# A change to a kernel

A Trainium2 kernel in raw Bass. Each change is traced through the code before it is run; then its result is given, and at the end why.

## The kernel

This version passes the check below. Parts that the changes do not touch are left out, as marked.

~~~python
import concourse.bass as bass
from concourse import mybir
from contextlib import ExitStack
F32 = mybir.dt.float32
I32 = mybir.dt.int32
BF16 = mybir.dt.bfloat16
ALU = mybir.AluOpType
ACT = mybir.ActivationFunctionType
AXX = mybir.AxisListType.X
class Chain:
    def __init__(self, eng, sem):
        self.eng, self.sem, self.n, self.passed = eng, sem, 0, 0
    def mark(self, ins):
        ins.then_inc(self.sem, 1)
        self.n += 1
        return self.n
    def need(self, n):
        self.eng.wait_ge(self.sem, self.passed + n)
        self.eng.nop(nofuse=True)
    def step(self, ins):
        self.need(self.mark(ins))
def wait(eng, sem, value):
    if isinstance(value, int) and value <= 0:
        return
    eng.wait_ge(sem, value)
    eng.nop(nofuse=True)
LAG = 5
A_STEPS, B_STEPS = 62, 26
def over_groups(eng, groups, body, chain=None, per_pass=0):
    pairs = (groups - LAG) // 2
    assert LAG + 2 * pairs == groups
# ... lines 32 to 44 left out
def gnn(nc, x, src, dst, edge_attr, edge_w, edge_w2, W, b, deg_coeff, coeff_param, scale_param,
        We1, be1, We2, be2, Wn1, bn1, Wn2, bn2, out):
    N, F = x.shape
    E, EF = edge_attr.shape
    P = 128
    T = -(-E // P)
    G = 4
    GROUPS = T // G
    assert T == GROUPS * G
    FULL = E // T
    REST = E - FULL * T
    assert FULL == P - 1
    R = 8
    CH = P * R
    CHUNKS = 2 * GROUPS
    B_STEP = -(-(N - CH - GROUPS * CH) // (GROUPS - 1))
    B0 = N - CH - (GROUPS - 1) * B_STEP
    assert B0 <= GROUPS * CH and B_STEP <= CH
    EPS_LN, EPS_SIM = 1e-5, 1e-8
    SPLIT, LOW = 65023.5, 255.5
    PAD_KEY = N + P - 1
    SKIP = 1 << 20
    C = 2 * P
    assert P * C >= T * P and T < C and T * P <= 1 << 15 and PAD_KEY < 2 * 65024
    FILLER = float(2.0 ** 127)
    META = EF + 2
    ZR = -(-(N + 2 * P) // (GROUPS * P)) * P
    sums = nc.dram_tensor("prop_sums", [GROUPS * ZR, F], F32, kind="Internal").ap()
    prop = nc.dram_tensor("prop_sorted", [T * P, F], F32, kind="Internal").ap()
    meta = nc.dram_tensor("edge_rows", [T * P, META], F32, kind="Internal").ap()
    ctx = ExitStack()
    with ctx:
        def sb(name, shape, dt=F32):
            return ctx.enter_context(nc.sbuf_tensor(name, shape, dt))
        def ps(name):
            return ctx.enter_context(nc.psum_tensor(name, [P, 512], F32))
        def sem(name):
            return ctx.enter_context(nc.semaphore(name))
        ident = sb("ident", [P, P])
        lane = sb("lane", [P, 1], I32)
        edge_no = sb("edge_no", [P, T], I32)
        bits = sb("bits", [P, 7], I32)
        signs = sb("signs", [P, 7])
        turn = sb("turn", [P, 8])
# ... lines 89 to 103 left out
        PARTS = (0, 32, 64)
# ... lines 105 to 113 left out
        bn1_col = sb("bn1_col", [P, 1])
        par = sb("par", [P, 6])
        par_work = sb("par_work", [P, 8])
        warm = sb("warm", [1, 1])
        cs = sb("cs", [P, 3])
        src_i = sb("src_i", [P, T], I32)
        dst_i = sb("dst_i", [P, T], I32)
        key = sb("key", [P, T + 1])
        key_next = sb("key_next", [P, T])
        key_prev = sb("key_prev", [P, T])
        more = sb("more", [P, T])
        link = sb("link", [P, T])
        last = sb("last", [P, T])
        src_at = sb("src_at", [P, T], I32)
        edge_at = sb("edge_at", [P, T], I32)
        sum_at = sb("sum_at", [P, T], I32)
        out_at = sb("out_at", [P, T], I32)
        edge = sb("edge", [P, T, META])
        y_all = sb("y_all", [P, T, 2 * F])
        y_flat = y_all[:, :, :].rearrange("p t f -> p (t f)")
        stage = y_all[:, 0:9, :]
        AT = 9 * 2 * F
        edge_st = y_flat[:, AT:AT + T * META].rearrange("p (t w) -> p t w", w=META)
        AT += T * META
        ZW = ZR // P * F
        zero = y_flat[:, AT:AT + ZW]
        ZERO_TILE = AT // (2 * F)
        AT += ZW
        order = [y_flat[:, AT + C * k:AT + C * (k + 1)] for k in range(2)]
        AT += 2 * C
        src_f, dst_f, ew, ew2, tmp_a, tmp_b, base, low, sgn = (
            y_flat[:, AT + C * k:AT + C * k + T] for k in range(9))
        AT += 9 * C
        val, tag, flip = (y_flat[:, AT + C * k:AT + C * k + T + 1] for k in range(3))
        AT += 3 * C
        assert AT <= T * 2 * F
        xg = [sb(f"xg{q}", [P, G, 2 * F]) for q in range(2)]
        xt = [sb(f"xt{q}", [P, G * P]) for q in range(2)]
# ... lines 152 to 163 left out
        NE = 3 * G
# ... lines 165 to 178 left out
        x1e = sqd[:, :].rearrange("p (g f) -> p g f", g=G)
        ht = x1d[0][0:F, :]
        mt = x1d[1][0:F, :]
        mores = [x1t[0:F, :], hd[0:F, :]]
        efg = vd[0][:, 0:P]
        eft = vd[1][:, 0:P]
        sqo = sqv[:, 0:G * F]
        p_t, p_x, p_w, p_z, p_s, p_d, p_e, p_o = (ps(n) for n in
                                                  ("p_t", "p_x", "p_w", "p_z", "p_s", "p_d", "p_e", "p_o"))
        pads_set = sem("pads_set"); zero_set = sem("zero_set"); consts_set = sem("consts_set")
        src_in = sem("src_in"); edges_in = sem("edges_in"); params_in = sem("params_in")
        rows_in = sem("rows_in"); weights_in = sem("weights_in"); ef_in = sem("ef_in")
        sums_zero = sem("sums_zero"); edge_st_set = sem("edge_st_set"); meta_out = sem("meta_out")
        wt_ps = sem("wt_ps"); wt_set = sem("wt_set"); weights_set = sem("weights_set")
        exps = sem("exps"); exp_in = sem("exp_in")
        order_set = sem("order_set"); order_ps = sem("order_ps"); order_read = sem("order_read")
        key_set = sem("key_set"); prev_set = sem("prev_set"); shifts_in = sem("shifts_in")
        at_set = sem("at_set"); flags_set = sem("flags_set")
        dve_chain = sem("dve_chain"); pool_chain = sem("pool_chain")
# ... lines 198 to 216 left out
        def live(i):
            return not isinstance(i, int) or 0 <= i < GROUPS
        def alive(d):
            return not isinstance(d, int) or 0 <= d < CHUNKS
        def least(a, b):
            return min(a, b) if isinstance(a, int) else a
        def grp(i):
            return bass.ds(i * G, G)
        def back(i):
            return bass.ds(i * -G + (GROUPS - 1) * G, G)
        def per_edge(a):
            return a[0:FULL * T].rearrange("(p t) -> p t", t=T), a[FULL * T:E].rearrange("(a t) -> a t", a=1)
        def row(a, n=P):
            return a.rearrange("(a f) -> a f", a=1).to_broadcast([n, a.shape[0]])
        def chunk(a, r0):
            return a[bass.ds(r0, CH), :].rearrange("(p r) f -> p (r f)", r=R)
        def chunk_no(i, half, lag):
            return i * 2 + (half - lag)
        def chunk_row(i, half, lag):
            odd = (half - lag) % 2
            k = i + (half - lag - odd) // 2
            return k * B_STEP + B0 if odd else k * CH
        def flipped(a):
            n = a.shape[-1]
            assert a.ap[-1][0] == 1
            return bass.AP(a.tensor, a.offset + (n - 1), list(a.ap[:-1]) + [[-1, n]])
        N_ROWS, N_WEIGHT = 8, 14
        block = ctx.enter_context(nc.Block())
        @block.sync
        def _(sp):
            zeroed = []
            def zero_sums(pieces):
                for _ in range(min(pieces, GROUPS - len(zeroed))):
                    c = len(zeroed)
                    sp.dma_start(sums[c * ZR:(c + 1) * ZR, :].rearrange("(p r) f -> p (r f)", p=P), zero)\
                        .then_inc(sums_zero, 16)
                    zeroed.append(c)
            sp.wait_ge(pads_set, 1)
            whole, rest = per_edge(src)
            sp.dma_start(src_i[0:FULL, :], whole).then_inc(src_in, 16)
            sp.dma_start(src_i[FULL:P, 0:REST], rest).then_inc(src_in, 16)
            sp.wait_ge(pads_set, 2)
            for a, t in ((dst, dst_i[:, :]), (edge_w, ew), (edge_w2, ew2)):
                whole, rest = per_edge(a)
                sp.dma_start(t[0:FULL, :], whole).then_inc(edges_in, 16)
                sp.dma_start(t[FULL:P, 0:REST], rest).then_inc(edges_in, 16)
            sp.dma_start(par[:, 0:3], row(coeff_param)).then_inc(params_in, 16)
            sp.dma_start(par[:, 3:4], row(scale_param)).then_inc(params_in, 16)
            sp.dma_start(par[:, 4:6], row(deg_coeff)).then_inc(params_in, 16)
            sp.wait_ge(zero_set, 1)
            sp.dma_start(edge_st[0:FULL, :, 0:EF], edge_attr[0:FULL * T, :].rearrange("(p t) f -> p t f", t=T))\
              .then_inc(ef_in, 16)
            sp.dma_start(edge_st[FULL:P, 0:REST, 0:EF], edge_attr[FULL * T:E, :].rearrange("(a t) f -> a t f", a=1))\
              .then_inc(ef_in, 16)
            rows = [(w2x[0:F, :], W), (w2x[F:P, :], W),
                    (brow[:, :], row(b)), (bn2_row[:, :], row(bn2)),
                    (be1_col[:, :], be1.rearrange("(f a) -> f a", a=1)),
                    (be2_col[:, :], be2.rearrange("(f a) -> f a", a=1)),
                    (bn1_col[0:F, :], bn1.rearrange("(f a) -> f a", a=1)),
                    (bn1_col[F:P, :], bn1.rearrange("(f a) -> f a", a=1))]
            assert len(rows) == N_ROWS
            for to, of in rows:
                sp.dma_start(to, of).then_inc(rows_in, 16)
            loads = [(stage[0:F, 0, 0:F], We1[:, F:P]), (stage[0:F, 0, F:P], We1[:, 0:F])]
            loads += [(stage[0:F, 1 + j, EF * j:EF * (j + 1)], We1[:, P:P + EF]) for j in range(G)]
            loads += [(stage[0:F, 5, 0:F], We2), (stage[0:F, 6, 0:F], Wn1[:, F:P]), (stage[0:F, 6, F:P], Wn1[:, 0:F]),
                      (stage[0:F, 7, 0:F], Wn1[:, 0:F]), (stage[F:P, 7, F:P], Wn1[:, 0:F]),
                      (stage[0:F, 8, 0:F], Wn2), (stage[F:P, 8, F:P], Wn2)]
            loads += [(stage[F:P, 5, 0:F], We2)]
            assert len(loads) == N_WEIGHT
            for to, of in loads:
                sp.dma_start(to, of).then_inc(weights_in, 16)
            zero_sums(20)
            sp.wait_ge(edge_st_set, 2)
            sp.wait_ge(ef_in, 32)
            sp.dma_start(meta.rearrange("(p t) w -> p (t w)", t=T), edge_st.rearrange("p t w -> p (t w)"))\
              .then_inc(meta_out, 16)
            zero_sums(GROUPS)
            sp.wait_ge(key_set, 1)
            sp.wait_ge(prev_set, 1)
            sp.dma_start(key_next[0:P - 1, :], key[1:P, 0:T]).then_inc(shifts_in, 16)
            sp.dma_start(key_next[P - 1:P, :], key[0:1, 1:T + 1]).then_inc(shifts_in, 16)
            sp.dma_start(key_prev[1:P, :], key[0:P - 1, 0:T]).then_inc(shifts_in, 16)
            sp.dma_start(key_prev[0:1, 1:T], key[P - 1:P, 0:T - 1]).then_inc(shifts_in, 16)
            def body_a(i, q, h):
                for half in range(2):
                    d = chunk_no(i, half, 0)
                    if alive(d):
                        wait(sp, xd_t, d)
                        sp.dma_start(xd[:, :], chunk(x, chunk_row(i, half, 0))).then_inc(xd_in, 16)
                if live(i - 2):
                    wait(sp, a_sum, i - 2 + 1)
                    sp.dma_start(prop[bass.ds((i - 2) * (G * P), G * P), :].rearrange("(g p) f -> p g f", p=P),
                                 sm[q][:, :, :]).then_inc(a_lin[q], 16)
            def body_b(i, q, h):
                if live(i):
                    wait(sp, b_pl_ps, i - 1)
                    sp.dma_start(pl[q][:, :, 0:F],
                                 prop[bass.ds(i * -(G * P) + (GROUPS - 1) * (G * P), G * P), :]
                                 .rearrange("(g p) f -> p g f", p=P)).then_inc(b_pl[q], 16)
# ... lines 317 to 319 left out
            sp.wait_ge(xdt_set, CHUNKS)
            sp.wait_ge(zd_ps, CHUNKS)
            over_groups(sp, GROUPS, body_b)
            sp.wait_ge(od_out, 16 * CHUNKS)
        @block.gpsimd
        def _(pool):
            ch = Chain(pool, pool_chain)
            nc.gpsimd.iota(edge_no[:, :], pattern=[[1, T]], base=0, channel_multiplier=T)
            nc.gpsimd.iota(lane[:, :], pattern=[[0, 1]], base=0, channel_multiplier=1).then_inc(consts_set, 1)
            ch.step(nc.gpsimd.memset(ident[:, :], 0.0))
            nc.gpsimd.affine_select(out=ident[:, :], in_=ident[:, :], compare_op=ALU.not_equal, fill=1.0,
                                    base=0, pattern=[[-1, P]], channel_multiplier=1).then_inc(consts_set, 1)
            def gather(to, table, index, done):
                nc.gpsimd.indirect_dma_start(to, None, table, bass.IndirectOffsetOnAxis(ap=index, axis=0))\
                    .then_inc(done, 16)
            def scatter(table, index, of, done):
                nc.gpsimd.indirect_dma_start(table, bass.IndirectOffsetOnAxis(ap=index, axis=0), of, None,
                                             bounds_check=N - 1, oob_is_err=False).then_inc(done, 16)
            def tiles(i):
                return range(i * G, (i + 1) * G)
            def dst_at(t):
                return edge[:, t, EF + 1:EF + 2].bitcast(I32)
            def edges(i):
                for t in tiles(i):
                    gather(edge[:, t, :], meta, edge_at[:, t:t + 1], a_edge[i % 2])
            pool.wait_ge(at_set, 1)
            pool.wait_ge(meta_out, 16)
            edges(0)
            edges(1)
            for i in range(GROUPS + 3):
                q = i % 2
                if i < GROUPS:
                    wait(pool, a_edge[q], (i // 2 + 1) * (16 * G))
                    wait(pool, a_xt_ps, i - 1)
                    for j, t in enumerate(tiles(i)):
                        gather(xg[q][:, j, F:2 * F], x, src_at[:, t:t + 1], a_xg[q])
# ... lines 356 to 358 left out
                if i == 2:
                    pool.wait_ge(sums_zero, 16 * GROUPS)
                    pool.wait_ge(flags_set, 1)
                if i >= 3:
                    wait(pool, a_sum, i - 3 + 1)
                    for j, t in enumerate(tiles(i - 3)):
                        scatter(sums, sum_at[:, t:t + 1], sm[1 - q][:, j, :], a_acc[1 - q])
            pool.wait_ge(a_acc[0], 16 * G * ((GROUPS + 1) // 2))
            pool.wait_ge(a_acc[1], 16 * G * (GROUPS // 2))
            for i in range(GROUPS + 3):
                q = i % 2
                if i < GROUPS:
                    wait(pool, b_v, i - 1)
                    for j, t in enumerate(tiles(GROUPS - 1 - i)):
                        gather(xg[q][:, j, 0:F], sums, dst_at(t), b_pg[q])
                if i == 2:
                    pool.wait_ge(od_out, 16 * CHUNKS)
                if i >= 3:
                    wait(pool, b_out, i - 3 + 1)
                    for j, t in enumerate(tiles(GROUPS - 1 - (i - 3))):
                        scatter(out, out_at[:, t:t + 1], sm[1 - q][:, j, :], b_sct[1 - q])
            pool.wait_ge(b_sct[0], 16 * G * ((GROUPS + 1) // 2))
            pool.wait_ge(b_sct[1], 16 * G * (GROUPS // 2))
        @block.tensor
        def _(pe):
            mm, tr = nc.tensor.matmul, nc.tensor.transpose
            pe.wait_ge(consts_set, 2)
            for n in range(2 * 8 + 1):
                pe.wait_ge(order_set, 2 * n + 2)
                tr(p_d[:, 0:P], order[0][:, 0:P], ident[:, :])
                tr(p_d[:, P:C], order[0][:, P:C], ident[:, :]).then_inc(order_ps, 1)
                if n == 1:
                    pe.wait_ge(weights_in, 16 * N_WEIGHT)
                    for k in range(9):
                        w_last = tr((p_w, p_z, p_s)[k // 4][:, (k % 4) * P:(k % 4 + 1) * P], stage[:, k, :],
                                    ident[:, :])
                    w_last.then_inc(wt_ps, 1)
            pe.wait_ge(weights_set, 1)
            pe.wait_ge(wt_set, 1)
            pe.wait_ge(order_read, 1)
            def rows_in_psum(p, kind, n):
                mm(p[:, 0:n * F], ones_b[:, :], rows8[:, kind, 0:n, :].rearrange("a r f -> a (r f)"),
                   start=True, stop=False)
            def with_row(p, left, right, kind):
                rows_in_psum(p, kind, R)
                for k in range(4):
                    s = slice(k * P, (k + 1) * P)
                    last_mm = mm(p[:, s], left[:, s], right, start=False, stop=k == 3)
                return last_mm
            def dense_in(i, half):
                d = chunk_no(i, half, 0)
                if alive(d):
                    wait(pe, xd_in, d * 16 + 16)
                    wait(pe, xdt_set, d)
                    for k in range(4):
                        last_mm = tr(p_d[:, k * P:(k + 1) * P], xd[:, k * P:(k + 1) * P], ident[:, :])
                    last_mm.then_inc(xd_t, 1)
            def dense_z(i, half):
                d = chunk_no(i, half, 1)
                if alive(d):
                    wait(pe, xdt_set, d + 1)
                    wait(pe, x1d_set, d)
                    with_row(p_e, xdt, z_w[:, :], ROW_Z).then_inc(zd_ps, 1)
            def dense_t(i, half):
                d = chunk_no(i, half, 3)
                if alive(d):
                    wait(pe, x1d_set, d + 1)
                    wait(pe, x1t_set, d)
                    of = x1d[(half - 3) % 2]
                    for k in range(4):
                        last_mm = tr(p_x[:, k * P:(k + 1) * P], of[:, k * P:(k + 1) * P], ident[:, :])
                    last_mm.then_inc(x1d_t, 1)
            def dense_h(i, half):
                d = chunk_no(i, half, 3)
                if alive(d):
                    wait(pe, x1t_set, d + 1)
                    wait(pe, hd_set, d)
                    mm(p_t[:, :], wt[:, 7, :], x1t[:, :], start=True, stop=True).then_inc(hd_ps, 1)
            def dense_o(i, half):
                d = chunk_no(i, half, 3)
                if alive(d):
                    wait(pe, hd_set, d + 1)
                    wait(pe, vd_set, d)
                    with_row(p_o, hd, n2_w[:, :], ROW_N2).then_inc(od_ps, 1)
            def body_a(i, q, h):
                if live(i):
                    wait(pe, a_xg[q], (h + 1) * (32 * G))
                    wait(pe, a_xt, i)
                    wait(pe, hd_set, chunk_no(i, 1, 4))
                    for j in range(G):
                        last_mm = tr(p_t[:, j * P:(j + 1) * P], xg[q][:, j, :], ident[:, :])
                    last_mm.then_inc(a_xt_ps, 1)
                if alive(chunk_no(i, 0, 3)):
                    wait(pe, a_run, least(i - 1, GROUPS))
                    wait(pe, a_links, least(i - 1, GROUPS))
                dense_t(i, 0)
                dense_in(i, 0)
                if alive(chunk_no(i, 0, 3)):
                    wait(pe, a_xt, least(i + 1, GROUPS))
                dense_h(i, 0)
                if live(i):
                    wait(pe, a_xt, i + 1)
                    wait(pe, a_dot, i * G)
                    wait(pe, a_y, i)
                    wait(pe, a_whc, i)
                    wait(pe, a_sum, i - 2)
                    rows_in_psum(p_w, ROW_WH, R)
                    for j in range(G):
                        mm(p_w[:, j * P:(j + 1) * P], xt[0][:, j * P:(j + 1) * P], wh_w[:, :], start=False,
                           stop=j == G - 1)
                    rows_in_psum(p_s, ROW_C, G)
                    for j in range(G):
                        last_mm = mm(p_s[:, j * F:(j + 1) * F], xt[0][:, j * P:(j + 1) * P], wc_w[:, :], start=False,
                                     stop=j == G - 1)
                    last_mm.then_inc(a_wh_ps, 1)
                    with_row(p_z, xt[0], z_w[:, :], ROW_Z).then_inc(a_wh_ps, 1)
                if isinstance(i, int) and i == 0:
                    pe.wait_ge(weights_set, 2)
                dense_z(i, 0)
                dense_o(i, 0)
                dense_t(i, 1)
                dense_in(i, 1)
                if alive(chunk_no(i, 1, 3)):
                    wait(pe, a_xt, least(i + 1, GROUPS))
                dense_h(i, 1)
                if live(i - 2):
                    wait(pe, a_run, i - 2 + 1)
                    wait(pe, a_whc, least(i + 1, GROUPS))
                    for j in range(G):
                        last_mm = tr(p_s[:, (G + j) * F:(G + j + 1) * F], run[q][:, j * P:(j + 1) * P],
                                     ident[0:F, 0:F])
                    last_mm.then_inc(a_sum_ps, 1)
                if live(i - 1):
                    wait(pe, a_msg, i - 1 + 1)
                    wait(pe, a_link, i - 1 + 1)
                    if alive(chunk_no(i, 1, 3)):
                        wait(pe, x1t_set, chunk_no(i, 1, 3) + 1)
                    for j in range(G):
                        last_mm = tr(p_x[:, j * P:(j + 1) * P], msgl[:, j, :], ident[:, :])
                    last_mm.then_inc(a_msg_ps, 1)
                dense_z(i, 1)
                dense_o(i, 1)
# ... lines 501 to 551 left out
        def _(act):
            A = nc.scalar.activation
            act.wait_ge(exp_in, 1)
            A(par_work[:, 0:4], par_work[:, 0:4], ACT.Exp)
            A(tmp_a, tmp_a, ACT.Exp).then_inc(exps, 1)
            act.wait_ge(exps, 1)
            A(par_work[:, 3:4], par_work[:, 3:4], ACT.Ln, bias=1.0)
            A(tmp_a, tmp_a, ACT.Ln, bias=1.0).then_inc(exps, 1)
            act.wait_ge(exps, 2)
            A(warm[:, :], par_work[0:1, 3:4], ACT.Silu)
            act.wait_ge(edges_in, 96)
            nc.scalar.copy(edge_st[:, :, EF + 1].bitcast(I32), dst_i[:, :]).then_inc(edge_st_set, 1)
            act.wait_ge(wt_ps, 1)
            nc.scalar.copy(wt[:, 0:4, :].rearrange("p k f -> p (k f)"), p_w[:, :])
            nc.scalar.copy(wt[:, 4:8, :].rearrange("p k f -> p (k f)"), p_z[:, :])
            nc.scalar.copy(wt[:, 8, :], p_s[:, 0:P]).then_inc(wt_set, 1)
            def dense_xt(i, half):
                d = chunk_no(i, half, 0)
                if alive(d):
                    wait(act, xd_t, d + 1)
                    wait(act, zd_ps, d)
                    nc.scalar.copy(xdt[:, :], p_d[:, :]).then_inc(xdt_set, 1)
            def dense_sq(i, half):
                d = chunk_no(i, half, 1)
                if alive(d):
                    wait(act, zd_ps, d + 1)
                    wait(act, var1_set, d)
                    A(sqd[:, :], p_e[:, :], ACT.Square).then_inc(sqd_set, 1)
            def dense_x1t(i, half):
                d = chunk_no(i, half, 3)
                if alive(d):
                    wait(act, x1d_t, d + 1)
                    wait(act, hd_ps, d)
                    nc.scalar.copy(x1t[:, :], p_x[:, :]).then_inc(x1t_set, 1)
            def dense_silu(i, half):
                d = chunk_no(i, half, 3)
                if alive(d):
                    wait(act, hd_ps, d + 1)
                    wait(act, od_ps, d)
                    A(hd[:, :], p_t[:, :], ACT.Silu, bias=bn1_col[:, :]).then_inc(hd_set, 1)
            def dense_sqv(i, half):
                d = chunk_no(i, half, 4)
                if alive(d):
                    wait(act, vd_set, d + 1)
                    wait(act, var2_set, d)
                    A(sqv[:, :], vd[(half - 4) % 2][:, :], ACT.Square).then_inc(sqv_set, 1)
            def store(i, half):
                d = chunk_no(i, half, 5)
                if alive(d):
                    wait(act, od_set, d + 1)
                    wait(act, od_out, d * 16)
                    act.dma_start(chunk(out, chunk_row(i, half, 5)), od[:, :]).then_inc(od_out, 16)
            act.wait_ge(flags_set, 1)
            act.wait_ge(meta_out, 16)
            def body_a(i, q, h):
                if live(i):
                    wait(act, a_xt_ps, i + 1)
                    wait(act, a_wh_ps, i * 2)
                    nc.scalar.copy(xt[0][:, :], p_t[:, :]).then_inc(a_xt, 1)
                dense_x1t(i, 0)
                if live(i - 1):
                    wait(act, a_msg_ps, i - 1)
                    nc.scalar.copy(msgl[:, :, F:2 * F],
                                   link[:, grp(i - 1)].unsqueeze(2).to_broadcast([P, G, F])).then_inc(a_link, 1)
                dense_silu(i, 0)
                if live(i):
                    wait(act, a_wh_ps, i * 2 + 1)
                    wait(act, a_n2, i)
                    A(sq[:, :, :], p_w[:, :].rearrange("p (g f) -> p g f", g=G), ACT.Square)
                    nc.scalar.copy(wh[:, :, 0:F], p_w[:, :].rearrange("p (g f) -> p g f", g=G)[:, :, 0:F])\
                        .then_inc(a_wh, 1)
                    wait(act, a_msg, i - 1)
                    nc.scalar.copy(whc[q][:, :, :].rearrange("p g f -> p (g f)"), p_s[:, 0:G * F]).then_inc(a_whc, 1)
                dense_sqv(i, 0)
                dense_sq(i, 0)
                dense_xt(i, 0)
                store(i, 0)
                if isinstance(i, int) and i == 2:
                    act.wait_ge(sums_zero, 16 * GROUPS)
                if live(i):
                    wait(act, a_wh_ps, i * 2 + 2)
                    nc.scalar.copy(y_all[:, grp(i), :].rearrange("p g f -> p (g f)"), p_z[:, :]).then_inc(a_y, 1)
                dense_x1t(i, 1)
                dense_silu(i, 1)
                if live(i - 1):
                    wait(act, a_msg_ps, i - 1 + 1)
                    wait(act, a_run, i - 1)
                    nc.scalar.copy(links[:, :], p_x[F:P, :]).then_inc(a_links, 1)
                dense_sqv(i, 1)
                dense_sq(i, 1)
                dense_xt(i, 1)
                store(i, 1)
            def body_b(i, q, h):
                if live(i):
                    wait(act, b_pl_ps, i - 1)
                    nc.scalar.copy(pl[q][:, :, F:2 * F],
                                   more[:, back(i)].unsqueeze(2).to_broadcast([P, G, F])).then_inc(b_more, 1)
                if live(i - 1):
                    wait(act, b_ef_ps, i - 1)
                    nc.scalar.copy(efg.rearrange("p (g f) -> p g f", g=G), edge[:, back(i - 1), 0:EF]).then_inc(b_ef, 1)
                if live(i):
                    wait(act, b_pl_ps, i + 1)
                    wait(act, b_agg, i - 1)
                    nc.scalar.copy(mores[q], p_x[F:P, :]).then_inc(b_mores, 1)
                if live(i - 1):
                    wait(act, b_ef_ps, i)
                    wait(act, b_h_ps, i - 1)
                    nc.scalar.copy(eft, p_d[:, 0:P]).then_inc(b_eft, 1)
                    wait(act, b_xt_ps, i)
                    wait(act, b_o_ps, i - 2)
                    nc.scalar.copy(xt[1 - q][:, :], p_t[:, :]).then_inc(b_xt, 1)
                    wait(act, b_h_ps, i)
                    wait(act, b_m_ps, i - 1)
# ... lines 665 to 681 left out
            act.wait_ge(zd_ps, CHUNKS)
            act.wait_ge(od_ps, CHUNKS)
            act.wait_ge(od_set, CHUNKS)
            over_groups(act, GROUPS, body_b)
        @block.vector
        def _(dve):
            V = nc.vector
            TT, TS, STT, TTS = V.tensor_tensor, V.tensor_scalar, V.scalar_tensor_tensor, V.tensor_tensor_scan
            ch = Chain(dve, dve_chain)
            V.memset(src_i[96:P, :], PAD_KEY).then_inc(pads_set, 1)
            V.memset(dst_i[96:P, :], 0)
            V.memset(ew[96:P, :], 0.0)
            V.memset(ew2[96:P, :], 0.0).then_inc(pads_set, 1)
            V.memset(edge_st[96:P, REST:T, 0:EF], 0.0)
            V.memset(stage, 0.0)
            V.memset(zero, 0.0).then_inc(zero_set, 1)
            ch.step(V.memset(order[0][:, T:C], FILLER))
            dve.wait_ge(consts_set, 1)
            for k in range(7):
                t = ch.mark(TS(bits[:, k:k + 1], lane[:, :], k, 1, ALU.logical_shift_right, ALU.bitwise_and))
            ch.need(t)
            ch.step(TS(signs[:, :], bits[:, :], -2.0, 1.0, ALU.mult, ALU.add))
            ch.mark(TT(turn[:, 0:6], signs[:, 0:6], signs[:, 1:7], ALU.mult))
            ch.step(TS(turn[:, 6:7], signs[:, 6:7], -1.0, None, ALU.mult))
            dve.wait_ge(src_in, 32)
            ch.step(V.tensor_copy(src_f, src_i[:, :]))
            ch.mark(TS(sgn, src_f, SPLIT, -2.0, ALU.is_lt, ALU.mult))
            ch.step(TS(low, src_f, SPLIT, None, ALU.subtract))
            ch.step(STT(low, low, -1.0, low, ALU.mult, ALU.max))
            ch.step(TS(low.bitcast(I32), low, LOW, None, ALU.add))
            ch.mark(TS(sgn, sgn, 1.0, signs[:, 0:1], ALU.add, ALU.mult))
            ch.step(TS(low.bitcast(I32), low.bitcast(I32), 15, None, ALU.logical_shift_left))
            ch.step(TT(low.bitcast(I32), low.bitcast(I32), edge_no[:, :], ALU.bitwise_or))
            ch.mark(TT(order[0][:, 0:T], low, sgn, ALU.mult))
            ch.step(TS(order[0][:, T:C], order[0][:, T:C], signs[:, 0:1], None, ALU.mult))
            dve.wait_ge(params_in, 48)
            dve.wait_ge(edges_in, 96)
            ch.mark(V.tensor_copy(dst_f, dst_i[:, :]))
            ch.step(TS(ew2, ew2, par[:, 4:5], par[:, 5:6], ALU.mult, ALU.add))
            ch.step(TS(tmp_b, ew2, -1.0, None, ALU.mult))
            ch.mark(TT(tmp_a, ew2, tmp_b, ALU.min))
            ch.step(V.tensor_reduce(par_work[:, 4:5], par[:, 0:3], AXX, ALU.max))
            ch.mark(TS(par_work[:, 0:3], par[:, 0:3], par_work[:, 4:5], None, ALU.subtract))
            ch.step(TS(par_work[:, 5:6], par[:, 3:4], -1.0, None, ALU.mult))
            TT(par_work[:, 3:4], par_work[:, 5:6], par[:, 3:4], ALU.min).then_inc(exp_in, 1)
            def pairs(a, bit):
                v = a.rearrange("p (a two b) -> p a two b", two=2, b=1 << bit)
                return v[:, :, 0, :], v[:, :, 1, :]
            def mirrored(a, bit):
                low_half, high_half = pairs(a, bit)
                return low_half, flipped(high_half)
            at = [0, 0]
            def compare(split, bit, done=None):
                lo, hi = split(order[at[0]], bit)
                at[0] = 1 - at[0]
                lo_to, hi_to = split(order[at[0]], bit)
                lower, higher = TT(lo_to, lo, hi, ALU.min), TT(hi_to, lo, hi, ALU.max)
                if done:
                    lower.then_inc(done, 1)
                    higher.then_inc(done, 1)
                else:
                    ch.mark(lower)
                    ch.step(higher)
            def turned(steps):
                at[1] += 1
                dve.wait_ge(order_ps, at[1])
                at[0] = steps % 2
                ch.step(V.tensor_copy(order[at[0]], p_d[:, 0:C]))
            def stage_of_columns(bits_of, split=pairs):
                for bit in bits_of:
                    compare(split if bit == bits_of[0] else pairs, bit)
            for k in range(1, 8):
                stage_of_columns(range(k - 1, -1, -1), mirrored)
            dve.wait_ge(exps, 2)
            ch.step(STT(tmp_b, ew2, 0.0, tmp_a, ALU.max, ALU.add))
            ch.mark(TT(base, tmp_b, ew, ALU.mult))
            ch.step(TT(dst_f, src_f, dst_f, ALU.not_equal))
            TT(edge_st[:, :, EF], base, dst_f, ALU.mult).then_inc(edge_st_set, 1)
            for k in range(8, 16):
                first, second = ((turn[:, k - 8:k - 7],) * 2 if k < 14 else
                                 (signs[:, 6:7], turn[:, 6:7]) if k == 14 else (1.0, -1.0))
                assert at[0] == 0
                TS(order[0][:, 0:P], order[0][:, 0:P], first, None, ALU.mult).then_inc(order_set, 1)
                TS(order[0][:, P:C], order[0][:, P:C], second, None, ALU.mult).then_inc(order_set, 1)
                turned(k - 7)
                for bit in range(k - 8, -1, -1):
                    compare(pairs, bit, order_set if bit == 0 else None)
                assert at[0] == 0
                turned(7)
                for bit in range(6, -1, -1):
                    compare(pairs, bit, order_set if bit == 0 and k == 15 else None)
            dve.wait_ge(order_ps, at[1] + 1)
            V.tensor_copy(val, p_d[:, 0:T + 1]).then_inc(order_read, 1)
            dve.wait_ge(order_read, 1)
            ch.mark(TS(tag.bitcast(I32), val.bitcast(I32), 1, 16, ALU.logical_shift_left, ALU.logical_shift_right))
            ch.mark(TS(flip, val, 0.0, -2.0, ALU.is_lt, ALU.mult))
            ch.step(TS(edge_at[:, :], val[:, 0:T].bitcast(I32), 17, 17, ALU.logical_shift_left,
                       ALU.logical_shift_right))
            ch.step(TS(tag, tag.bitcast(I32), LOW, None, ALU.subtract))
            ch.step(STT(tag, flip, 1.0, tag, ALU.add, ALU.mult))
            TS(key[:, :], tag, SPLIT, None, ALU.add).then_inc(key_set, 1)
            V.memset(key_prev[0:1, 0:1], -1.0).then_inc(prev_set, 1)
            dve.wait_ge(key_set, 1)
            TS(src_at[:, :], key[:, 0:T], float(N - 1), None, ALU.min).then_inc(at_set, 1)
            ch.step(STT(par_work[:, 6:7], par[:, 3:4], 0.0, par_work[:, 3:4], ALU.max, ALU.add))
            ch.step(V.tensor_reduce(par_work[:, 5:6], par_work[:, 0:3], AXX, ALU.add))
            ch.step(V.reciprocal(par_work[:, 7:8], par_work[:, 5:6]))
            ch.step(TS(cs[:, :], par_work[:, 0:3], par_work[:, 7:8], par_work[:, 6:7], ALU.mult, ALU.mult))
            ch.step(V.memset(wh_w[:, :], 0.0))
            ch.step(V.memset(z_w[:, :], 0.0))
# ... lines 792 to 798 left out
            for _, of, mean in centred:
                t = ch.mark(V.tensor_reduce(mean, of[:, :], AXX, ALU.add))
            ch.need(t)
            for _, _, mean in centred:
                t = ch.mark(TS(mean, mean, 1.0 / F, None, ALU.mult))
            ch.need(t)
            for to, of, mean in centred:
                ch.mark(TS(to[:, :], of[:, :], mean, None, ALU.subtract))
            ch.step(TT(w2z[:, :], ident[:, 0:F], ident[:, F:P], ALU.add))
            ch.mark(TS(zrow[:, :], brow_c[:, :], cs[:, 2:3], None, ALU.mult))
            ch.step(TS(w2z[:, :], w2z[:, :], -1.0 / F, None, ALU.add))
            for lo, hi in ((0, F), (F, P)):
                ch.mark(V.tensor_copy(wh_w[lo:hi, lo:hi], w2x[lo:hi, :]))
            ch.step(STT(w2z[:, :], w2c[:, :], cs[:, 2:3], w2z[:, :], ALU.mult, ALU.add))
            ch.mark(V.tensor_copy(wc_w[0:F, :], w2c[0:F, :]))
            ch.mark(V.tensor_copy(z_w[0:F, 0:F], w2z[0:F, :]))
# ... lines 815 to 818 left out
            for k, p0 in enumerate(PARTS):
                rows_ins = V.tensor_copy(rows8[p0:p0 + 1, :, :, :],
                                         left[p0:p0 + 1, :, :].unsqueeze(2).to_broadcast([1, 4, R, F]))
                if k < 2:
                    ch.mark(rows_ins)
                    ch.step(V.tensor_copy(part_b[:, :, :], left[:, :, :]))
                    ch.step(V.tensor_copy(part[:, :, :], part_b[:, :, :]))
                    ch.step(TT(left[:, :, :], left[:, :, :], part[:, :, :], ALU.subtract))
                else:
                    rows_ins.then_inc(weights_set, 1)
            dve.wait_ge(wt_set, 1)
            ch.step(V.tensor_reduce(rmean[:, 2:3], wt[:, 8, :], AXX, ALU.add))
            ch.step(TS(rmean[:, 2:3], rmean[:, 2:3], 1.0 / F, None, ALU.mult))
            ch.mark(V.tensor_copy(n2x[F:P, :], ident[F:P, F:P]))
            ch.mark(TS(n2_w[0:F, 0:F], wt[0:F, 8, 0:F], rmean[0:F, 2:3], None, ALU.subtract))
            ch.mark(TS(n2x[0:F, :], wt[0:F, 8, 0:F], rmean[0:F, 2:3], None, ALU.subtract))
            TS(n2_w[F:P, F:P], wt[F:P, 8, F:P], rmean[F:P, 2:3], None, ALU.subtract).then_inc(weights_set, 1)
            dve.wait_ge(shifts_in, 64)
            ch.mark(TT(more[:, :], key[:, 0:T], key_next[:, :], ALU.is_equal))
            t = ch.mark(TT(link[:, :], key[:, 0:T], key_prev[:, :], ALU.is_equal))
            ch.mark(TT(last[:, :], key[:, 0:T], key_next[:, :], ALU.not_equal))
            ch.need(t)
            ch.step(STT(sum_at[:, :], more[:, :], float(SKIP), key[:, 0:T], ALU.mult, ALU.add))
            STT(out_at[:, :], link[:, :], float(SKIP), key[:, 0:T], ALU.mult, ALU.add).then_inc(flags_set, 1)
            dve.wait_ge(flags_set, 1)
            def r8(a):
                return a[:, :].rearrange("p (r f) -> p r f", f=F)
            V1, V2 = slice(NE, NE + R), slice(NE + R, NE + 2 * R)
            def bc(a, n):
                return a.unsqueeze(2).to_broadcast([P, a.shape[1], n])
            def halves(a):
                return a.rearrange("p g (h f) -> p (g h) f", f=F)
# ... lines 851 to 865 left out
            ROOT_STEPS = 11
            def variances(ch, cols):
                return ch.mark(TS(rv[:, cols], raw[:, cols], 1.0 / F, EPS_LN, ALU.mult, ALU.add))
            def dense_x1(i, half):
                d = chunk_no(i, half, 2)
                if alive(d):
                    wait(dve, vd_set, d - 1)
                    TT(r8(x1d[half % 2]), r8(p_e), bc(ry[:, V1], F), ALU.mult).then_inc(x1d_set, 1)
            def dense_out(i, half):
                d = chunk_no(i, half, 5)
                if alive(d):
                    wait(dve, od_out, d * 16)
                    TT(r8(od), r8(vd[(half - 5) % 2]), bc(ry[:, V2], F), ALU.mult).then_inc(od_set, 1)
            def dense_v(i, half):
                d = chunk_no(i, half, 4)
                if alive(d):
                    wait(dve, od_ps, d + 1)
                    wait(dve, od_set, d - 1)
                    TT(vd[half % 2][:, :], p_o[:, :], x1d[half % 2][:, :], ALU.add).then_inc(vd_set, 1)
            def dense_var1(i, half):
                d = chunk_no(i, half, 1)
                if alive(d):
                    wait(dve, sqd_set, d + 1)
                    V.tensor_reduce(raw[:, V1], r8(sqd), AXX, ALU.add).then_inc(var1_set, 1)
            def dense_var2(i, half):
                d = chunk_no(i, half, 4)
                if alive(d):
                    wait(dve, sqv_set, d + 1)
                    V.tensor_reduce(raw[:, V2], r8(sqv), AXX, ALU.add).then_inc(var2_set, 1)
            ch = Chain(dve, a_chain)
            ch.step(V.memset(raw[:, :], 1.0))
            ch.step(V.memset(rv[:, :], 1.0))
            def begin_roots(i, half):
                wait(dve, var1_set, least(chunk_no(i, half, 2) + 1, CHUNKS))
                wait(dve, var2_set, least(chunk_no(i, half, 5) + 1, CHUNKS))
                ch.need(variances(ch, slice(NE, NE + 2 * R)))
            def body_a(i, q, h):
# ... lines 903 to 927 left out
                if old:
                    ch.need(t)
                    wait(dve, a_whc, i)
                    wait(dve, a_msg_ps, i - 1)
                    TT(msgl[:, :, 0:F], whc[1 - q][:, :, :], bc(sc1[:, :], F), ALU.mult).then_inc(a_msg, 1)
                roots = alive(chunk_no(i, 1, 2)) or alive(chunk_no(i, 1, 5))
                if roots:
# ... lines 935 to 980 left out
            def body_b(i, q, h):
# ... lines 982 to 997 left out
                if live(i - 1):
                    wait(dve, b_xt_ps, i - 1)
                    TT(halves(x1e), halves(wh[:, :, :]), bc(ry[:, 0:2 * G], F), ALU.mult).then_inc(b_x1, 1)
                if live(i - 3):
                    wait(dve, b_sct[1 - q], (h - 2 + q) * (16 * G))
                    TT(sm[1 - q][:, :, :], p_o[:, 0:G * F].rearrange("p (g f) -> p g f", f=F),
                       bc(ry[:, 2 * G:NE], F), ALU.mult).then_inc(b_out, 1)
                if live(i):
# ... lines 1006 to 1009 left out
                    wait(dve, b_pg[q], (h + 1) * (16 * G))
                    TT(wh[:, :, 0:F], xg[q][:, :, 0:F], y_all[:, back(i), 0:F], ALU.add).then_inc(b_v, 1)
                if live(i - 1):
                    wait(dve, b_m, i)
                    t = ch.mark(TTS(flipped(xt[1 - q][0:F, :]), flipped(mores[1 - q]), flipped(mt), carry[:, q:q + 1],
                                    ALU.mult, ALU.add))
                if live(i):
                    wait(dve, b_sq, i + 1)
                    V.tensor_reduce(raw[:, 0:2 * G], halves(sq[:, :, :]), AXX, ALU.add).then_inc(b_var, 1)
                if live(i - 1):
                    ch.need(t)
# ... lines 1021 to 1026 left out
_INS = ['x', 'src', 'dst', 'edge_attr_32', 'edge_weight', 'edge_weight_n2', 'L0_gnn_W', 'L0_gnn_b',
        'L0_gnn_deg_coeff', 'L0_gnn_coeff_param', 'L0_gnn_scale_param', 'L1_gnn_We1', 'L1_gnn_be1', 'L1_gnn_We2',
        'L1_gnn_be2', 'L1_gnn_Wn1', 'L1_gnn_bn1', 'L1_gnn_Wn2', 'L1_gnn_bn2']
_OUTS = [((100000, 64), 'float32')]
def kernel(**inputs):
# ... lines 1032 to 1037 left out
    for name in _INS:
        a = _np.ascontiguousarray(inputs[name])
        arrays[f"in_{name}_dram"] = a
        args.append(nc.dram_tensor(f"in_{name}_dram", a.shape, _mybir.dt.from_np(a.dtype), kind="ExternalInput").ap())
    for i, (shape, dtype) in enumerate(_OUTS):
        dt = _mybir.dt.from_np(_np.dtype(dtype))
        args.append(nc.dram_tensor(f"out_{i}_dram", shape, dt, kind="ExternalOutput").ap())
# ... lines 1045 to 1048 left out
~~~

## The check

Each version is built for the chip and then run in the instruction-level simulator with its race detector on. The run must end, and the outputs must be finite and agree with the reference within bounds. A version can fail by a data race, a semaphore race, a deadlock, NaN or inf, wrong values, a read of memory that it has not written, or a refusal by the build. The simulator fills memory that was never written with NaN and refuses most reads of bytes that still belong to an earlier tile.

## Change 1, to the kernel above

~~~diff
--- before.py
+++ after.py
@@ -135,6 +135,8 @@
         AT = 9 * 2 * F
         edge_st = y_flat[:, AT:AT + T * META].rearrange("p (t w) -> p t w", w=META)
         AT += T * META
+        ef_st = y_flat[:, AT:AT + T * EF]
+        AT += T * EF
         ZW = ZR // P * F
         zero = y_flat[:, AT:AT + ZW]
         ZERO_TILE = AT // (2 * F)
@@ -185,7 +187,7 @@
         sqo = sqv[:, 0:G * F]
         p_t, p_x, p_w, p_z, p_s, p_d, p_e, p_o = (ps(n) for n in
                                                   ("p_t", "p_x", "p_w", "p_z", "p_s", "p_d", "p_e", "p_o"))
-        pads_set = sem("pads_set"); zero_set = sem("zero_set"); consts_set = sem("consts_set")
+        src_pad = sem("src_pad"); pads_set = sem("pads_set"); zero_set = sem("zero_set"); consts_set = sem("consts_set")
         src_in = sem("src_in"); edges_in = sem("edges_in"); params_in = sem("params_in")
         rows_in = sem("rows_in"); weights_in = sem("weights_in"); ef_in = sem("ef_in")
         sums_zero = sem("sums_zero"); edge_st_set = sem("edge_st_set"); meta_out = sem("meta_out")
@@ -251,11 +253,11 @@
                     sp.dma_start(sums[c * ZR:(c + 1) * ZR, :].rearrange("(p r) f -> p (r f)", p=P), zero)\
                         .then_inc(sums_zero, 16)
                     zeroed.append(c)
-            sp.wait_ge(pads_set, 1)
+            sp.wait_ge(src_pad, 1)
             whole, rest = per_edge(src)
             sp.dma_start(src_i[0:FULL, :], whole).then_inc(src_in, 16)
             sp.dma_start(src_i[FULL:P, 0:REST], rest).then_inc(src_in, 16)
-            sp.wait_ge(pads_set, 2)
+            sp.wait_ge(pads_set, 1)
             for a, t in ((dst, dst_i[:, :]), (edge_w, ew), (edge_w2, ew2)):
                 whole, rest = per_edge(a)
                 sp.dma_start(t[0:FULL, :], whole).then_inc(edges_in, 16)
@@ -263,10 +265,10 @@
             sp.dma_start(par[:, 0:3], row(coeff_param)).then_inc(params_in, 16)
             sp.dma_start(par[:, 3:4], row(scale_param)).then_inc(params_in, 16)
             sp.dma_start(par[:, 4:6], row(deg_coeff)).then_inc(params_in, 16)
-            sp.wait_ge(zero_set, 1)
-            sp.dma_start(edge_st[0:FULL, :, 0:EF], edge_attr[0:FULL * T, :].rearrange("(p t) f -> p t f", t=T))\
+            sp.wait_ge(zero_set, 2)
+            sp.dma_start(ef_st[0:FULL, :], edge_attr[0:FULL * T, :].rearrange("(p t) f -> p (t f)", t=T))\
               .then_inc(ef_in, 16)
-            sp.dma_start(edge_st[FULL:P, 0:REST, 0:EF], edge_attr[FULL * T:E, :].rearrange("(a t) f -> a t f", a=1))\
+            sp.dma_start(ef_st[FULL:P, 0:REST * EF], edge_attr[FULL * T:E, :].rearrange("(a t) f -> a (t f)", a=1))\
               .then_inc(ef_in, 16)
             rows = [(w2x[0:F, :], W), (w2x[F:P, :], W),
                     (brow[:, :], row(b)), (bn2_row[:, :], row(bn2)),
@@ -286,18 +288,8 @@
             assert len(loads) == N_WEIGHT
             for to, of in loads:
                 sp.dma_start(to, of).then_inc(weights_in, 16)
-            zero_sums(20)
-            sp.wait_ge(edge_st_set, 2)
-            sp.wait_ge(ef_in, 32)
-            sp.dma_start(meta.rearrange("(p t) w -> p (t w)", t=T), edge_st.rearrange("p t w -> p (t w)"))\
-              .then_inc(meta_out, 16)
+            sp.wait_ge(zero_set, 3)
             zero_sums(GROUPS)
-            sp.wait_ge(key_set, 1)
-            sp.wait_ge(prev_set, 1)
-            sp.dma_start(key_next[0:P - 1, :], key[1:P, 0:T]).then_inc(shifts_in, 16)
-            sp.dma_start(key_next[P - 1:P, :], key[0:1, 1:T + 1]).then_inc(shifts_in, 16)
-            sp.dma_start(key_prev[1:P, :], key[0:P - 1, 0:T]).then_inc(shifts_in, 16)
-            sp.dma_start(key_prev[0:1, 1:T], key[P - 1:P, 0:T - 1]).then_inc(shifts_in, 16)
             def body_a(i, q, h):
                 for half in range(2):
                     d = chunk_no(i, half, 0)
@@ -326,9 +318,20 @@
             ch = Chain(pool, pool_chain)
             nc.gpsimd.iota(edge_no[:, :], pattern=[[1, T]], base=0, channel_multiplier=T)
             nc.gpsimd.iota(lane[:, :], pattern=[[0, 1]], base=0, channel_multiplier=1).then_inc(consts_set, 1)
+            pool.wait_ge(consts_set, 1)
+            ch.step(nc.gpsimd.memset(dst_i[96:P, :], 0))
+            ch.step(nc.gpsimd.memset(ew[96:P, :], 0.0))
+            nc.gpsimd.memset(ew2[96:P, :], 0.0).then_inc(pads_set, 1)
+            pool.wait_ge(pads_set, 1)
             ch.step(nc.gpsimd.memset(ident[:, :], 0.0))
             nc.gpsimd.affine_select(out=ident[:, :], in_=ident[:, :], compare_op=ALU.not_equal, fill=1.0,
                                     base=0, pattern=[[-1, P]], channel_multiplier=1).then_inc(consts_set, 1)
+            pool.wait_ge(consts_set, 2)
+            nc.gpsimd.memset(stage, 0.0).then_inc(zero_set, 1)
+            pool.wait_ge(zero_set, 1)
+            nc.gpsimd.memset(ef_st[96:P, REST * EF:T * EF], 0.0).then_inc(zero_set, 1)
+            pool.wait_ge(zero_set, 2)
+            nc.gpsimd.memset(zero, 0.0).then_inc(zero_set, 1)
             def gather(to, table, index, done):
                 nc.gpsimd.indirect_dma_start(to, None, table, bass.IndirectOffsetOnAxis(ap=index, axis=0))\
                     .then_inc(done, 16)
@@ -387,7 +390,7 @@
                 pe.wait_ge(order_set, 2 * n + 2)
                 tr(p_d[:, 0:P], order[0][:, 0:P], ident[:, :])
                 tr(p_d[:, P:C], order[0][:, P:C], ident[:, :]).then_inc(order_ps, 1)
-                if n == 1:
+                if n == 9:
                     pe.wait_ge(weights_in, 16 * N_WEIGHT)
                     for k in range(9):
                         w_last = tr((p_w, p_z, p_s)[k // 4][:, (k % 4) * P:(k % 4 + 1) * P], stage[:, k, :],
@@ -560,11 +563,22 @@
             act.wait_ge(exps, 2)
             A(warm[:, :], par_work[0:1, 3:4], ACT.Silu)
             act.wait_ge(edges_in, 96)
-            nc.scalar.copy(edge_st[:, :, EF + 1].bitcast(I32), dst_i[:, :]).then_inc(edge_st_set, 1)
+            nc.scalar.copy(edge_st[:, :, EF + 1].bitcast(I32), dst_i[:, :])
+            act.wait_ge(ef_in, 32)
+            nc.scalar.copy(edge_st[:, :, 0:EF], ef_st.rearrange("p (t f) -> p t f", f=EF)).then_inc(edge_st_set, 1)
+            act.wait_ge(edge_st_set, 2)
+            act.dma_start(meta.rearrange("(p t) w -> p (t w)", t=T), edge_st.rearrange("p t w -> p (t w)"))\
+               .then_inc(meta_out, 16)
             act.wait_ge(wt_ps, 1)
             nc.scalar.copy(wt[:, 0:4, :].rearrange("p k f -> p (k f)"), p_w[:, :])
             nc.scalar.copy(wt[:, 4:8, :].rearrange("p k f -> p (k f)"), p_z[:, :])
             nc.scalar.copy(wt[:, 8, :], p_s[:, 0:P]).then_inc(wt_set, 1)
+            act.wait_ge(key_set, 1)
+            act.wait_ge(prev_set, 1)
+            act.dma_start(key_next[0:P - 1, :], key[1:P, 0:T]).then_inc(shifts_in, 16)
+            act.dma_start(key_next[P - 1:P, :], key[0:1, 1:T + 1]).then_inc(shifts_in, 16)
+            act.dma_start(key_prev[1:P, :], key[0:P - 1, 0:T]).then_inc(shifts_in, 16)
+            act.dma_start(key_prev[0:1, 1:T], key[P - 1:P, 0:T - 1]).then_inc(shifts_in, 16)
             def dense_xt(i, half):
                 d = chunk_no(i, half, 0)
                 if alive(d):
@@ -688,13 +702,7 @@
             V = nc.vector
             TT, TS, STT, TTS = V.tensor_tensor, V.tensor_scalar, V.scalar_tensor_tensor, V.tensor_tensor_scan
             ch = Chain(dve, dve_chain)
-            V.memset(src_i[96:P, :], PAD_KEY).then_inc(pads_set, 1)
-            V.memset(dst_i[96:P, :], 0)
-            V.memset(ew[96:P, :], 0.0)
-            V.memset(ew2[96:P, :], 0.0).then_inc(pads_set, 1)
-            V.memset(edge_st[96:P, REST:T, 0:EF], 0.0)
-            V.memset(stage, 0.0)
-            V.memset(zero, 0.0).then_inc(zero_set, 1)
+            V.memset(src_i[96:P, :], PAD_KEY).then_inc(src_pad, 1)
             ch.step(V.memset(order[0][:, T:C], FILLER))
             dve.wait_ge(consts_set, 1)
             for k in range(7):
@@ -714,16 +722,6 @@
             ch.step(TT(low.bitcast(I32), low.bitcast(I32), edge_no[:, :], ALU.bitwise_or))
             ch.mark(TT(order[0][:, 0:T], low, sgn, ALU.mult))
             ch.step(TS(order[0][:, T:C], order[0][:, T:C], signs[:, 0:1], None, ALU.mult))
-            dve.wait_ge(params_in, 48)
-            dve.wait_ge(edges_in, 96)
-            ch.mark(V.tensor_copy(dst_f, dst_i[:, :]))
-            ch.step(TS(ew2, ew2, par[:, 4:5], par[:, 5:6], ALU.mult, ALU.add))
-            ch.step(TS(tmp_b, ew2, -1.0, None, ALU.mult))
-            ch.mark(TT(tmp_a, ew2, tmp_b, ALU.min))
-            ch.step(V.tensor_reduce(par_work[:, 4:5], par[:, 0:3], AXX, ALU.max))
-            ch.mark(TS(par_work[:, 0:3], par[:, 0:3], par_work[:, 4:5], None, ALU.subtract))
-            ch.step(TS(par_work[:, 5:6], par[:, 3:4], -1.0, None, ALU.mult))
-            TT(par_work[:, 3:4], par_work[:, 5:6], par[:, 3:4], ALU.min).then_inc(exp_in, 1)
             def pairs(a, bit):
                 v = a.rearrange("p (a two b) -> p a two b", two=2, b=1 << bit)
                 return v[:, :, 0, :], v[:, :, 1, :]
@@ -752,11 +750,16 @@
                     compare(split if bit == bits_of[0] else pairs, bit)
             for k in range(1, 8):
                 stage_of_columns(range(k - 1, -1, -1), mirrored)
-            dve.wait_ge(exps, 2)
-            ch.step(STT(tmp_b, ew2, 0.0, tmp_a, ALU.max, ALU.add))
-            ch.mark(TT(base, tmp_b, ew, ALU.mult))
-            ch.step(TT(dst_f, src_f, dst_f, ALU.not_equal))
-            TT(edge_st[:, :, EF], base, dst_f, ALU.mult).then_inc(edge_st_set, 1)
+            dve.wait_ge(params_in, 48)
+            dve.wait_ge(edges_in, 96)
+            ch.mark(V.tensor_copy(dst_f, dst_i[:, :]))
+            ch.step(TS(ew2, ew2, par[:, 4:5], par[:, 5:6], ALU.mult, ALU.add))
+            ch.step(TS(tmp_b, ew2, -1.0, None, ALU.mult))
+            ch.mark(TT(tmp_a, ew2, tmp_b, ALU.min))
+            ch.step(V.tensor_reduce(par_work[:, 4:5], par[:, 0:3], AXX, ALU.max))
+            ch.mark(TS(par_work[:, 0:3], par[:, 0:3], par_work[:, 4:5], None, ALU.subtract))
+            ch.step(TS(par_work[:, 5:6], par[:, 3:4], -1.0, None, ALU.mult))
+            TT(par_work[:, 3:4], par_work[:, 5:6], par[:, 3:4], ALU.min).then_inc(exp_in, 1)
             for k in range(8, 16):
                 first, second = ((turn[:, k - 8:k - 7],) * 2 if k < 14 else
                                  (signs[:, 6:7], turn[:, 6:7]) if k == 14 else (1.0, -1.0))
@@ -768,6 +771,12 @@
                     compare(pairs, bit, order_set if bit == 0 else None)
                 assert at[0] == 0
                 turned(7)
+                if k == 9:
+                    dve.wait_ge(exps, 2)
+                    ch.step(STT(tmp_b, ew2, 0.0, tmp_a, ALU.max, ALU.add))
+                    ch.mark(TT(base, tmp_b, ew, ALU.mult))
+                    ch.step(TT(dst_f, src_f, dst_f, ALU.not_equal))
+                    TT(edge_st[:, :, EF], base, dst_f, ALU.mult).then_inc(edge_st_set, 1)
                 for bit in range(6, -1, -1):
                     compare(pairs, bit, order_set if bit == 0 and k == 15 else None)
             dve.wait_ge(order_ps, at[1] + 1)
~~~

### Trace

**Step 1. Hunks in order.**
- Layout: `ef_st`, T*EF columns of `y_flat`, goes in before `zero`. Everything after it moves, and so does `ZERO_TILE`.
- Semaphores: `src_pad` is new, `pads_set` now counts to 1 and `zero_set` to 3.
- SP head: waits on `src_pad` 1, `pads_set` 1 and `zero_set` 2. The edge_attr DMAs now write `ef_st`.
- SP tail: waits on `zero_set` 3, then issues all zero_sums. The meta DMA and the four shift DMAs leave SP.
- Pool: memsets of `dst_i`, `ew`, `ew2`, `stage`, `ef_st` and `zero`.
- PE: the stage transposes move from n == 1 to n == 9 (p_w, p_z, p_s).
- ACT: copies `ef_st` into `edge_st`, issues the meta DMA, and issues the shift DMAs after `wt_set`.
- DVE: seven memsets become one. The edge-weight preparation moves after the column sorts, and the final weight product moves to k == 9.

**Step 2. Sizes.** Does the layout still fit? G*EF fills the 128 columns of `efg`, so EF = 32 and META = 34. E is not printed. The asserts and `over_groups` require GROUPS odd and at least 49, with T below 256. The smallest case is T = 196, GROUPS = 49. Then stage is 1152, edge_st 6664 (end 7816), ef_st 6272 (end 14088), zero 1024 (end 15112), order 512, nine arrays 2304 and three arrays 768, ending at 18696. The limit is 196*128 = 25088. At T = 252 the sum is 1152 + 8568 + 8064 + 832 + 512 + 2304 + 768 = 22200, against 32256. `assert AT <= T * 2 * F` holds in both cases, and the views are disjoint. No SBUF tensor grows.

**Step 3. Pads.** Are rows 96 to 127 filled before the DMAs overwrite them? Pool runs `ch.step` for `dst_i`, `ch.step` for `ew`, then `ew2 ... then_inc(pads_set, 1)`, so the count of 1 comes after all three. SP waits for it before the six edges_in DMAs. `src_i` has its own chain: DVE memset, `src_pad` 1, SP. Readers wait for `src_in` 32 or `edges_in` 96, both full counts. Pool writes SBUF only, which is legal. These bytes are ordered.

**Step 4. `consts_set` and the Pool chain.** The lane iota takes it to 1, Pool waits for 1, and affine_select later takes it to 2. DVE's wait for 1 can be met only by lane. `edge_no` is issued ahead of lane on the FIFO Pool queue, and the two iotas are adjacent as before. The Trainium skill warns that Q7 cores do not order one another; here each core's rows are its own, and the completion of lane joins all eight cores, each of which has finished its `edge_no` share first. The chain marks are 1, 2, 3, each waited for at once. `ident` is set to zero with a step before affine_select reads it.

**Step 5. `zero_set`.** Pool increments for stage (1), ef_st (2) and zero (3), with waits for 1 and 2 between them, so each value has one meaning. SP waits for 2 before both the ef_st DMAs and the stage loads. It waits for 3 before the first `zero_sums`. No zero_sums call remains earlier, since the call with 20 is removed.

**Step 6. `ef_st` coverage.** Is every byte the ACT copy reads written? With T = 196 and E = 25000 (one value that fits), REST = 108. One DMA writes rows 0 to 126, all 6272 columns; source "(p t) f -> p (t f)" has the same count. The second writes row 127, columns 0 to 3455. The memset fills rows 96 to 127 from column 3456. Row 127 is therefore complete. Its `ef_st.rearrange` gives [128, 196, 32], matching `edge_st[:, :, 0:EF]`. Descriptors are 127 long rows, far below the 65,535 limit.

**Step 7. Meta DMA.** Does it see all three parts of `edge_st`? The dst copy no longer has an increment. The next ACT instruction is the EF copy, which carries it, and ACT is strict FIFO, so its completion follows the dst copy. The wait `edge_st_set` 2 needs that increment plus DVE's; only two exist, so neither can stand in for the other. The dst copy writes column 33, the EF copy 0 to 31, DVE column 32: disjoint bytes. Pool and ACT both wait for `meta_out` 16 before using the result or overwriting the source.

**Step 8. Cycle through ACT.** Can ACT's wait on DVE at k == 9 close a loop? DVE reaches `exp_in` after the column sorts, needing only src_in, params_in and edges_in from SP. ACT then produces exps 2. At k = 8 DVE turns with order_ps 1 and 2, at k = 9 with 3 and 4. PE supplies those for n = 0 to 3 without any ACT signal. DVE then waits for exps 2, already obtainable, and increments edge_st_set. ACT moves on to `wt_ps`.

**Step 9. PE at n == 9.** It needs order_set 20, DVE's twentieth increment at k = 12, then `weights_in` from SP, which depends only on Pool. `wt_ps` lets ACT pass. p_w, p_z and p_s differ from p_d, which DVE reads, so no bank is shared. ACT's copies follow `w_last`; PE later waits for `wt_set` before reusing the banks. The loop continues to n = 16 with no missing count.

**Step 10. Shifts on ACT.** DVE raises `key_set` and `prev_set`, then waits for `wt_set` before `shifts_in` 64. ACT raises wt_set before waiting for key_set, so the order is consistent. Four DMAs give 64. The memset of `key_prev[0:1, 0:1]` is disjoint from the DMA into 1:T and is waited for. Then DVE gives flags_set, which ACT awaits next. No cycle remains.

**Step 11. Moved DVE values.** `dst_f`, `ew2`, `tmp_a`, `tmp_b` and `base` do not overlap `order`. `src_f` is written once and lasts to k = 9. The exp_in TT follows steps which cover the marked tmp_a and par_work writes. At k = 9, `turned(7)` leaves at[0] = 1 and the block does not touch it. DVE writes `tmp_b` after waiting for exps 2, and ACT never reads it. The product `base, dst_f` is preceded by a step covering the marked base.

**Step 12. Overwrites by `y_all`.** Group 0 covers tiles 0 to 3 in stage; PE's reads precede wt_ps, which ACT awaited. From tile 9 lies edge_st, guarded by meta_out. ef_st starts at tile 61 and its only reader is ACT, whose completion edge_st_set confirmed. `zero` starts at tile 110, and ACT waits for `sums_zero` 16*GROUPS at i == 2. The sort arrays end before flags_set. No printed line uses ZERO_TILE; its value only grows.

**Step 13. SP runs ahead.** Without key_set, SP may issue the first `xd` load earlier. Its declaration is omitted; no printed setup instruction touches xd, and the second load waits for xd_t 1. In body_a, prop stores wait for a_sum. Removing the key wait exposes no printed access.

**Step 14. Weighing.** No fault follows from the printed lines. The riskiest new access is ACT's meta DMA reading `edge_st` after a dst copy without its own increment; `act.wait_ge(edge_st_set, 2)`, with the later EF copy carrying the increment on a FIFO engine, closes it. Remaining doubt lies with the xd layout. The forecast is a pass.

Verdict before the run: it passes the check (chance of passing: 87 in 100).

### Result

The version passed the check.

## Why change 1 passed

A near version failed with a data race:

~~~text
RaceCondition: Serialization hazard (Pool instruction with Q7 core 6 writing SBUF partitions 96-111 then Pool instruction with Q7 core 0 writing SBUF partitions 96-111): the earlier instruction is Pool instruction #7 and engine Pool is only synchronized with Pool instructions through #4 when the current instruction issues; two Q7 cores both reading, or both writing, the same 16 SBUF partitions at the same time can corrupt data and hang the Pool engine (seen on trn2 hardware). Make the Pool engine wait for the earlier instruction's completion before it issues the current one.
Earlier instruction:
[cut]
~~~

From that version to this one:

~~~diff
--- before.py
+++ after.py
@@ -319,12 +319,17 @@
             nc.gpsimd.iota(edge_no[:, :], pattern=[[1, T]], base=0, channel_multiplier=T)
             nc.gpsimd.iota(lane[:, :], pattern=[[0, 1]], base=0, channel_multiplier=1).then_inc(consts_set, 1)
-            nc.gpsimd.memset(dst_i[96:P, :], 0)
-            nc.gpsimd.memset(ew[96:P, :], 0.0)
+            pool.wait_ge(consts_set, 1)
+            ch.step(nc.gpsimd.memset(dst_i[96:P, :], 0))
+            ch.step(nc.gpsimd.memset(ew[96:P, :], 0.0))
             nc.gpsimd.memset(ew2[96:P, :], 0.0).then_inc(pads_set, 1)
+            pool.wait_ge(pads_set, 1)
             ch.step(nc.gpsimd.memset(ident[:, :], 0.0))
             nc.gpsimd.affine_select(out=ident[:, :], in_=ident[:, :], compare_op=ALU.not_equal, fill=1.0,
                                     base=0, pattern=[[-1, P]], channel_multiplier=1).then_inc(consts_set, 1)
+            pool.wait_ge(consts_set, 2)
             nc.gpsimd.memset(stage, 0.0).then_inc(zero_set, 1)
+            pool.wait_ge(zero_set, 1)
             nc.gpsimd.memset(ef_st[96:P, REST * EF:T * EF], 0.0).then_inc(zero_set, 1)
+            pool.wait_ge(zero_set, 2)
             nc.gpsimd.memset(zero, 0.0).then_inc(zero_set, 1)
             def gather(to, table, index, done):
~~~

The likeliest place to break was the Pool setup, where memsets of `dst_i[96:P, :]`, `ew[96:P, :]`, `ew2[96:P, :]` and `ef_st[96:P, ...]` alternate with operands that start at partition 0. The message gives the rule: two Q7 cores must not both write the same 16 partitions at the same time. Cores are counted from the operand's start, so partitions 96-111 belong to core 6 for `lane`, `ident`, `stage` or `zero`, and to core 0 for a `[96:P]` operand. The buffers may differ; the partitions are enough.

Four waits cover the four switches: `pool.wait_ge(consts_set, 1)` before `dst_i`, `pool.wait_ge(pads_set, 1)` before `ident`, `pool.wait_ge(zero_set, 1)` before `ef_st`, and `pool.wait_ge(zero_set, 2)` before `zero`. The near version lacked all four and stopped with core 6, then core 0, writing partitions 96-111. Likely the pair is an iota and the `dst_i` memset, the first such switch; the message names no buffers. The other switches as separate failures: not run.

The two `ch.step` additions and `pool.wait_ge(consts_set, 2)` separate operands with equal starts, so this rule does not need them.

On a chip. No chip run of this version is shown, and a pass in the simulator leaves that open.

The trace in hindsight. The forecast was right. Steps 3 to 5 cover the right lines, but for data order and semaphore meaning only. Step 4 cites the Q7 warning for the two iotas, both with start 0, and never compares start 0 with start 96; step 5 lists the waits for 1 and 2 without that reason. So the riskiest access was not the meta DMA named in step 14. Recounting 18696, 22200, REST = 108, order_set 20 and tiles 61 and 110 agrees. Step 9 says that `weights_in` depends only on Pool; SP also waits for `src_pad`, which DVE raises with its first memset, so the slip is harmless. Step 6 rested on an assumed E; step 13 on the omitted declaration of `xd`. The pass settles those doubts in the simulator only.

To carry over. When memsets move onto Pool, list each operand's start partition in issue order. Wherever the start changes and the partitions overlap, check that Pool waits for the earlier instruction's completion, even when the buffers differ.
